# A change to a kernel

A Trainium2 kernel in raw Bass. Each change is traced through the code before it is run; then its result is given, and at the end why.

## The inputs

From the reference program:

~~~python
kernel_name = 'mk_conv_seq_d4_conv_nchw256_r2_b2a622'
~~~

The reference program's inputs, by name, type and shape:

~~~text
x: float32 [4, 128, 32, 32]
L0_conv_Wq: float32 [32, 128]
L0_conv_Wk: float32 [32, 128]
L0_conv_Wv: float32 [32, 128]
L0_conv_Wp: float32 [128, 32]
L1_conv_w1: float32 [32, 128]
L1_conv_bn1_g: float32 [32]
L1_conv_bn1_b: float32 [32]
L1_conv_bn1_m: float32 [32]
L1_conv_bn1_v: float32 [32]
L1_conv_woff: float32 [27, 32, 3, 3]
L1_conv_boff: float32 [27]
L1_conv_w2: float32 [32, 32, 3, 3]
L1_conv_dcn_b: float32 [32]
L1_conv_bn2_g: float32 [32]
L1_conv_bn2_b: float32 [32]
L1_conv_bn2_m: float32 [32]
L1_conv_bn2_v: float32 [32]
L1_conv_w3: float32 [128, 32]
L1_conv_bn3_g: float32 [128]
L1_conv_bn3_b: float32 [128]
L1_conv_bn3_m: float32 [128]
L1_conv_bn3_v: float32 [128]
L2_conv_wq: float32 [16, 128]
L2_conv_bq: float32 [16]
L2_conv_wk: float32 [16, 128]
L2_conv_bk: float32 [16]
L2_conv_wv: float32 [128, 128]
L2_conv_bv: float32 [128]
L2_conv_gamma: float32 [1, 128, 1, 1]
L3_conv_gn_w: float32 [128]
L3_conv_gn_b: float32 [128]
L3_conv_Wq: float32 [128, 128]
L3_conv_bq: float32 [128]
L3_conv_Wk: float32 [128, 128]
L3_conv_bk: float32 [128]
L3_conv_Wv: float32 [128, 128]
L3_conv_bv: float32 [128]
L3_conv_Wp: float32 [128, 128]
L3_conv_bp: float32 [128]
~~~

## The kernel

This version passes the check below. Parts that the changes do not touch are left out, as marked.

~~~python
import numpy as np
import concourse.bass as bass
from concourse import mybir
from contextlib import ExitStack
BATCH, C, H, W = 4, 128, 32, 32
N = H * W
P = 128
TILES = N // P
ROWS = P // W
HALF = 512
R = 32
QK2 = C // 8
TAPS = 9
CORNERS = 4
# ... lines 15 to 21 left out
OFFS = 3 * TAPS
TAPS_A_TURN = 3
TURNS = TAPS // TAPS_A_TURN
TR = TAPS_A_TURN * R
# ... lines 26 to 43 left out
def build(nc, x_dram, weights_dram, out_dram):
    fp32, fp32r, bf16, int32 = mybir.dt.float32, mybir.dt.float32r, mybir.dt.bfloat16, mybir.dt.int32
    ALU, ACT, X = mybir.AluOpType, mybir.ActivationFunctionType, mybir.AxisListType.X
# ... lines 47 to 49 left out
    with ctx:
# ... lines 51 to 56 left out
        def wt(name, rows=P):
            a, b = AT[name]
            return wts[0:rows, a:b]
        ident = wt("ident")
        xall = sb("xall", [P, BATCH, N])
        x3 = sb("x3", [P, N])
        h3 = sb("h3", [P, N])
        o3T = h3[:, :].rearrange("p (t c) -> p t c", c=C)
        q_stack = [sb(f"q_stack{n}", [P, N], fp32r) for n in range(2)]
        k_stack = [sb(f"k_stack{n}", [P, N], fp32r) for n in range(2)]
# ... lines 67 to 70 left out
        vT = sb("vT", [P, TILES, C + 1])
        expT = sb("expT", [P, TILES, N])
        inv0 = sb("inv0", [P, TILES])
        inv = sb("inv", [P, TILES])
        oT = sb("oT", [P, TILES, C])
        bn_std = sb("bn_std", [P, 3])
        bn_s = sb("bn_s", [P, 3])
# ... lines 78 to 83 left out
        probsT = sb("probsT", [P, N])
        at = 0
# ... lines 86 to 97 left out
        h2 = sb("h2", [P, HALF // 2])
        x2_sum = oT[:, :, :].rearrange("p t c -> p (t c)")
# ... lines 100 to 107 left out
        q3 = offs4 = sb("q3_offs4", [P, N])
        k3 = sb("k3", [P, N])
        v3T = sb("v3T", [P, TILES, C])
        u3 = sb("u3", [P, C])
# ... lines 112 to 114 left out
        neg_max3 = sb("neg_max3", [P, TILES])
        denom3 = sb("denom3", [P, TILES])
        inv3 = sb("inv3", [P, TILES])
        probs = sb("probs", [P, 2, N])
# ... lines 119 to 123 left out
        pa, pq, pc, pd = pb("pa"), pb("pq"), pb("pc"), pb("pd")
        a0, a1 = pa[:, 0:HALF], pa[:, HALF:N]
        b0, b1 = pq[:, 0:HALF], pq[:, HALF:N]
        c0, c1 = pc[:, 0:HALF], pc[:, HALF:N]
        d0, d1 = pd[:, 0:HALF], pd[:, HALF:N]
# ... lines 129 to 131 left out
        x_in = [sem(f"x_in{b}") for b in range(BATCH)]
# ... lines 133 to 148 left out
        off_mm, off_read, mask_exp = sem("off_mm"), sem("off_read"), sem("mask_exp")
# ... lines 150 to 157 left out
        w2_mm, h2_ready, w3_mm = sem("w2_mm"), sem("h2_ready"), sem("w3_mm")
        x2_added, x2_ready = sem("x2_added"), sem("x2_ready")
        qk2_mm = sem("qk2_mm")
        k2_high, k2_ready = sem("k2_high"), sem("k2_ready")
        q2_high, q2_ready = sem("q2_high"), sem("q2_ready")
        k2_copied = sem("k2_copied")
        v2_mm, v2_ready = sem("v2_mm"), sem("v2_ready")
        s2_mm, max2_done = sem("s2_mm"), sem("max2_done")
        shift2_ready, shift2_mm, shift2_done = sem("shift2_ready"), sem("shift2_mm"), sem("shift2_done")
        t2_mm, exp2_done = sem("t2_mm"), sem("exp2_done")
        o2_mm, o2_norm, tr2_mm = sem("o2_mm"), sem("o2_norm"), sem("tr2_mm")
        x3_base = sem("x3_base")
        mom_ready, g_mm = sem("mom_ready"), sem("g_mm")
        gvar_ready, gstd_ready, h3_ready = sem("gvar_ready"), sem("gstd_ready"), sem("h3_ready")
        k3_mm, k3_ready = sem("k3_mm"), sem("k3_ready")
        q3_mm, q3_ready = sem("q3_mm"), sem("q3_ready")
        v3_mm, v3_ready = sem("v3_mm"), sem("v3_ready")
        s3_mm, max3_done, exp3_done = sem("s3_mm"), sem("max3_done"), sem("exp3_done")
        inv3_done, pt_mm, pt_copied = sem("inv3_done"), sem("pt_mm"), sem("pt_copied")
        o3_mm, o3_norm, tr3_mm = sem("o3_mm"), sem("o3_norm"), sem("tr3_mm")
        x3s_ready = sem("x3s_ready")
        y_ready, y_out = sem("y_ready"), sem("y_out")
        block = ctx.enter_context(nc.Block())
        def half(h):
            return slice(h * HALF, (h + 1) * HALF)
        def tile(t):
            return slice(t * P, (t + 1) * P)
        def quarter(c, n=1):
            return slice(c * R, (c + n) * R)
        def s0_pair(b, t):
            return pa if b else (pa, pc)[t % 2]
        def shift0_bank(b, h):
            return (a0, a1)[h] if b else d0
        def v0_bank(b):
            return (c1 if b else d1)[:, 0:TILES * R]
        def e0_bank(j):
            return (b0, b1)[j % 2]
        def o0_bank(b, h):
            return c0 if b else (c0, c1)[h]
# ... lines 197 to 201 left out
            return outs_before(b) + (h + 1) * (2 if b else 1)
        def p0_bank(b, i):
            return c1 if b else (pd, pq)[i][:, :]
        def tr0_bank(b, i):
# ... lines 206 to 220 stand in the diff
            sp.dma_start(wts[:, FIRST:WIDTH], weights_dram[:, FIRST:WIDTH]).then_inc(weights_in, 16)
            for b in range(2, BATCH):
                sp.dma_start(xall[:, b, :], x_view[b]).then_inc(x_in[b], 16)
            for b in range(BATCH):
# ... lines 225 to 230 left out
            for b in range(BATCH):
                for h in range(2):
                    sp.wait_ge(y_ready, 2 * b + h + 1)
                    sp.dma_start(out_view[b, :, half(h)], y[:, half(h)]).then_inc(y_out, 16)
            sp.wait_ge(y_out, 32 * BATCH)
            for n in range(2):
                sp.wait_ge(tab_out[n], 32 * (BATCH // 2))
        @block.gpsimd
        def _(pool):
            for b in range(BATCH):
                pool.wait_ge(rows_ready, b + 1)
                pool.wait_ge(tab_out[b % 2], 32 * (b // 2) + 32)
                for t in range(TILES):
                    if b:
                        pool.wait_ge(slot_free, TILES * (b - 1) + t + 1)
                    for k in range(TAPS):
                        at = t * TAPS + k
                        nc.gpsimd.indirect_dma_start(
                            got[:, t, k, :], None, tables[b % 2],
                            bass.IndirectOffsetOnAxis(ap=rows_all[:, b, at:at + 1], axis=0)).then_inc(got_sem[t], 16)
        @block.tensor
        def _(pe):
            def l0_qk(b, h):
# ... lines 254 to 256 left out
                elif h == 0:
# ... lines 258 to 261 left out
                nc.tensor.matmul(pa[:, half(h)], wt("wqk0"), xall[:, b, half(h)], start=True, stop=True).then_inc(qk0_mm, 1)
            def l0_v(b):
# ... lines 264 to 272 left out
                for j in range(TILES):
                    last = nc.tensor.matmul(v0_bank(b)[:, j * R:(j + 1) * R], xall[:, b, tile(j)], wt("wv0"),
                                            start=True, stop=True)
                last.then_inc(v0_mm, 1)
            def scores(t, stack, pair, done):
                for h in range(2):
                    last = nc.tensor.matmul(pair[:, half(h)], q_stack[stack][0:3 * R, tile(t)],
                                            k_stack[stack][0:3 * R, half(h)], start=True, stop=True)
                last.then_inc(done, 1)
# ... lines 282 to 290 left out
            def shift_rows(h, bank, done):
                for t in range(4 * h, 4 * h + 4):
                    last = nc.tensor.matmul(bank[3 * R:4 * R, (t - 4 * h) * P:(t - 4 * h + 1) * P], shift[:, t, :],
                                            ident16[:, :], start=True, stop=True)
                last.then_inc(done, 1)
# ... lines 296 to 302 left out
            def shifted_scores(h, j, stack, bank, done):
                nc.tensor.matmul(bank, k_stack[stack][:, tile(j)], q_stack[stack][:, half(h)], start=True, stop=True)\
                    .then_inc(done, 1)
# ... lines 306 to 314 left out
            def l0_values(b, h, g):
# ... lines 316 to 323 left out
                for n in range(2):
                    j = 2 * g + n
                    last = nc.tensor.matmul(o0_bank(b, h)[2 * R * n:2 * R * (n + 1), :], vT0[:, j, :], expT[:, j, half(h)],
                                            start=g == 0, stop=g == TILES // 2 - 1)
                if g == TILES // 2 - 1:
                    last.then_inc(o0_mm, 1)
            def l0_out(b, i):
                tiles = out_tiles(b, i)
                pe.wait_ge(o4_copied, 2 * b + tiles[0] // 4 + 1)
                if b:
                    pe.wait_ge(x1_ready, outs_before(b) + i)
                    pe.wait_ge(v0_ready, min(b + 2, BATCH))
                    pe.wait_ge(tab_copied, 3 * b)
                for n, t in enumerate(tiles):
                    last = nc.tensor.matmul(p0_bank(b, i)[:, 2 * n * P:2 * n * P + P + 1], o4[:, tile(t)], wt("wp0"),
                                            start=True, stop=True)
                last.then_inc(p0_mm, 1)
            def l0_turn(b, i):
                pe.wait_ge(n0_done, outs_before(b) + i + 1)
                for n, t in enumerate(out_tiles(b, i)):
                    last = nc.tensor.transpose(tr0_bank(b, i)[:, tile(n)], on4[:, t, :], ident)
                last.then_inc(tr0_mm, 1)
            def l1_conv1(b, h):
# ... lines 347 to 349 left out
                if b and h == 0:
                    pe.wait_ge(off_read, b)
                if b and h:
                    pe.wait_ge(cells_done, 2 * CORNERS * b + CORNERS)
                nc.tensor.matmul(conv1_bank(b, h), wt("w1"), xall[:, b, half(h)], start=True, stop=True).then_inc(conv1_mm, 1)
            def l1_table(b, n):
                if n == 0:
                    pe.wait_ge(cells_done, 2 * CORNERS * b + 2 * CORNERS)
                    pe.wait_ge(v0_ready, min(b + 2, BATCH) if b else 1)
                if b or n:
                    pe.wait_ge(tab_copied, 3 * b + n)
                for k in PIECES[n]:
                    last = nc.tensor.transpose(c1[:, k % 4 * P:(k % 4 + 1) * P], strided[:, k, :], ident)
                last.then_inc(tab_mm, 1)
            def l1_offsets(b, h):
# ... lines 365 to 367 left out
                for n, (oy, ox) in enumerate(PLACES):
                    last = nc.tensor.matmul(conv1_bank(b, h)[quarter(n), :], wt("woff")[:, quarter(n)],
                                            cells[:, h * H // 2 + oy:(h + 1) * H // 2 + oy, ox:ox + W],
                                            start=True, stop=True)
                last.then_inc(off4_mm, 1)
            def l1_offsets_turn(b):
                pe.wait_ge(off4_copied, 2 * b + 2)
                for t in range(TILES):
                    last = nc.tensor.matmul(d0[:, t * OFFS:(t + 1) * OFFS], offs4[:, tile(t)], wt("osum"),
                                            start=True, stop=True)
                last.then_inc(off_mm, 1)
            def l1_turn(b, t):
# ... lines 380 to 382 left out
                if b and t == 0:
                    pe.wait_ge(h2_ready, b)
                if b or t:
                    pe.wait_ge(st_copied, TILES * b + t)
                for g in range(TURNS):
                    last = nc.tensor.transpose(d1[0:TR, g * P:(g + 1) * P], samples[:, t % 2, g * TR:(g + 1) * TR], ident)
# ... lines 389 to 394 stand in the diff
                                                samplesT[:, g, c * N // 4:(c + 1) * N // 4],
                                                start=g == 0, stop=g == TURNS - 1)
                last.then_inc(w2_mm, 1)
            def l1_conv3(b):
                pe.wait_ge(h2_ready, b + 1)
# ... lines 400 to 469 stand in the diff
                nc.tensor.matmul(c1[:, 0:C], wt("wvT3"), wt("wp3"), start=True, stop=True)
                nc.tensor.matmul(c1[:, C:C + 1], wt("wp3"), wt("bv3"), start=True, stop=True).then_inc(setup_pe, 1)
            def l3_groups(b):
                pe.wait_ge(mom_ready, b + 1)
# ... lines 474 to 520 stand in the diff
                    l0_qk(0, h)
                l0_v(0)
                for t in range(6):
                    l0_scores(0, t)
# ... lines 525 to 634 left out
            def between():
                b = BATCH - 1
# ... lines 637 to 644 left out
                for t in range(4, TILES):
                    l1_turn(0, t)
            def second_begin(b):
                for h in range(2):
# ... lines 649 to 655 stand in the diff
                for j in range(TILES):
                    l2_shifted(b, 0, j)
                    if j == 1:
                        l2_scores(b, 6)
# ... lines 660 to 678 left out
                l2_values(b, 7)
                l2_turn(b, 1)
                l3_groups(b)
                for h in range(2):
# ... lines 683 to 698 stand in the diff
                        second_begin(b + 1)
                    l3_values(b, t)
                    if more and t == 5:
                        l1_conv2(b + 1)
# ... lines 703 to 705 left out
            for b in range(1, BATCH):
# ... lines 707 to 711 left out
            for b in range(BATCH):
                second_step(b)
        @block.scalar
        def _(act):
            def copy(to, bank):
                return nc.scalar.activation(to, bank, ACT.Copy)
            def load_table(function, n):
                nc.scalar.activation(table_load[:, n:n + 1], wt("ones"), function)
            def l0_qk(b, h):
# ... lines 721 to 723 left out
                nc.scalar.activation(q_stack[b % 2][0:2 * R, half(h)], pa[0:2 * R, half(h)], ACT.Copy, scale=float(R) ** -0.5)\
                    .then_inc(q0_high, 1)
                copy(k_stack[b % 2][quarter(0), half(h)], pa[quarter(3), half(h)])
                copy(k_stack[b % 2][quarter(2), half(h)], pa[quarter(2), half(h)]).then_inc(k0_high, 1)
            def l0_v(b):
# ... lines 729 to 731 left out
                copy(vT0[:, :, 0:R], v0_bank(b).rearrange("p (j r) -> p j r", r=R)).then_inc(v0_ready, 1)
            def l0_shift(b, h):
                act.wait_ge(shift0_mm, 2 * b + h + 1)
                copy(q_stack[b % 2][quarter(3), half(h)], shift0_bank(b, h)[quarter(3), :]).then_inc(shift0_done, 1)
            def l0_exp(b, h, j):
# ... lines 737 to 739 left out
                nc.scalar.activation(expT[:, j, half(h)], e0_bank(j), ACT.Exp).then_inc(exp0_done, 1)
            def l0_values(b, h):
# ... lines 742 to 744 left out
                copy(o4[:, half(h)], o0_bank(b, h)).then_inc(o4_copied, 1)
            def l1_cells(b, h):
# ... lines 747 to 749 left out
                for c in range(CORNERS):
                    dy, dx = c // 2, c % 2
                    at = slice(1 - dy + h * H // 2, 1 - dy + (h + 1) * H // 2)
                    nc.scalar.activation(cells[quarter(c), at, 1 - dx:1 - dx + W],
                                         conv1_bank(b, h)[quarter(c), :].rearrange("p (a b) -> p a b", b=W), ACT.Relu,
                                         bias=bn_t[quarter(c), 0:1], scale=bn_s[quarter(c), 0:1]).then_inc(cells_done, 1)
            def l1_table(b, n):
# ... lines 757 to 760 left out
                copy(tabS[:, b % 2, first:first + chunks, :],
                     c1[:, 0:chunks * P].rearrange("p (k d) -> p k d", d=P)).then_inc(tab_copied, 1)
            def l1_offsets(b, h):
                act.wait_ge(off4_mm, 2 * b + h + 1)
                nc.scalar.activation(offs4[:, half(h)], conv1_bank(b, h), ACT.Identity, bias=wt("boff"))\
                    .then_inc(off4_copied, 1)
            def l1_mask(b):
                act.wait_ge(off_read, b + 1)
                nc.scalar.activation(mexp[:, :, :], offs[:, :, YX:OFFS], ACT.Exp, scale=-1.0).then_inc(mask_exp, 1)
            def l1_turn(b, t):
                act.wait_ge(st_mm, TILES * b + t + 1)
                copy(samplesT[:, :, tile(t)], d1[0:TR, 0:TURNS * P].rearrange("p (g n) -> p g n", g=TURNS))\
                    .then_inc(st_copied, 1)
            def l1_conv2(b):
                act.wait_ge(w2_mm, b + 1)
                nc.scalar.activation(h2[:, :], d1[:, 0:N // 4], ACT.Relu, bias=bn_t[:, 1:2], scale=bn_s[:, 1:2])\
                    .then_inc(h2_ready, 1)
            def l1_end(b, h):
                act.wait_ge(x2_added, 2 * b + h + 1)
                nc.scalar.activation(xall[:, b, half(h)], x2_sum[:, half(h)], ACT.Relu, bias=bn_t[:, 2:3])\
                    .then_inc(x2_ready, 1)
# ... lines 782 to 794 stand in the diff
                    act.wait_ge(h3_ready, 2 * b)
# ... lines 796 to 802 stand in the diff
                        act.wait_ge(o0_mm, 2 * BATCH)
# ... lines 804 to 810 stand in the diff
            def l3_deviation(b):
                act.wait_ge(gvar_ready, b + 1)
                nc.scalar.activation(gstd[:, :], gvar[:, :], ACT.Sqrt).then_inc(gstd_ready, 1)
            def l3_residual(b):
                act.wait_ge(mom_ready, b + 1)
                if b:
                    act.wait_ge(y_out, 32 * b)
                nc.scalar.activation(y[:, :], x3[:, :], ACT.Identity, bias=bp3s[:, :], scale=2.0 ** -0.5)\
# ... lines 819 to 843 stand in the diff
                l0_v(0)
                l0_shift(0, 0)
                for j in range(TILES):
                    l0_exp(0, 0, j)
# ... lines 848 to 867 left out
            def first_step(b):
                more, before = b + 1 < BATCH, b >= 2
# ... lines 870 to 913 left out
            def between():
                b = BATCH - 1
# ... lines 916 to 925 left out
                l1_turn(0, 6)
                l1_turn(0, 7)
            def second_begin(b):
                for h in range(2):
# ... lines 930 to 936 stand in the diff
                    l2_exp(b, 0, j)
                l2_shift(b, 1)
                for j in range(TILES):
# ... lines 940 to 946 left out
                load_table(ACT.Exp, 2 * b + 1)
                l3_residual(b)
                for h in range(2):
                    l3_k(b, h)
# ... lines 951 to 965 stand in the diff
                        for h in range(2):
                            l1_end(b + 1, h)
                    if more and t == 7:
                        second_begin(b + 1)
                l3_values(b, TILES - 1)
            for h in range(2):
                act.dma_start(xall[:, 0, half(h)], x_view[0, :, half(h)]).then_inc(x0_in[h], 16)
            act.dma_start(xall[:, 1, :], x_view[1]).then_inc(x_in[1], 16)
            act.wait_ge(setup_dve, 1)
            nc.scalar.activation(bn_std[:, :], bn_std[:, :], ACT.Sqrt).then_inc(setup_sqrt, 1)
            load_table(ACT.Exp, 2 * BATCH)
# ... lines 977 to 979 left out
            for b in range(1, BATCH):
# ... lines 981 to 986 left out
            for b in range(BATCH):
                second_step(b)
        @block.vector
        def _(dve):
            def low_part(stack, c, bank, at, h, before, op, done):
                nc.vector.scalar_tensor_tensor(stack[quarter(c), half(h)], bank[quarter(at), half(h)], before,
                                               stack[quarter(at), half(h)].bitcast(fp32), op, ALU.subtract)\
                    .then_inc(done, 1)
            def maximum(t, pair, done):
                nc.vector.tensor_reduce(neg_max[:, t:t + 1], pair[:, :], axis=X, op=ALU.max, negate=True)\
                    .then_inc(done, 1)
# ... lines 998 to 1004 left out
            def l0_qk(b, h):
                dve.wait_ge(q0_high, 2 * b + h + 1)
                low_part(q_stack[b % 2], 2, pa, 1, h, float(R) ** -0.5, ALU.mult, q0_ready)
                dve.wait_ge(k0_high, 2 * b + h + 1)
                low_part(k_stack[b % 2], 1, pa, 2, h, 0.0, ALU.add, k0_ready)
# ... lines 1010 to 1012 left out
            def l0_norm(b, i):
# ... lines 1014 to 1016 left out
                bank = p0_bank(b, i).rearrange("p (t c) -> p t c", c=2 * P)
# ... lines 1018 to 1022 left out
            def l0_add(b, i):
# ... lines 1024 to 1026 left out
                nc.vector.tensor_tensor(own, tr0_bank(b, i), own, ALU.add).then_inc(x1_ready, 1)
            def l1_rows(b):
                dve.wait_ge(off_mm, b + 1)
                nc.vector.tensor_copy(offs[:, :, :], d0[:, 0:TILES * OFFS].rearrange("p (t k) -> p t k", k=OFFS))\
                    .then_inc(off_read, 1)
# ... lines 1032 to 1036 left out
                nc.vector.tensor_scalar(low[:, :, :], yx[:, :, :], 0.5, ROUND, ALU.add, ALU.add)
# ... lines 1038 to 1040 left out
                nc.vector.scalar_tensor_tensor(rows_all[:, b, :].rearrange("p (t k) -> p t k", k=TAPS),
                                               low[:, :, 0:TAPS], float(CELLS), low[:, :, TAPS:YX],
                                               ALU.mult, ALU.add).then_inc(rows_ready, 1)
            def l1_corners(b):
                nc.vector.scalar_tensor_tensor(frac[:, :, :], yx[:, :, :], 1.0, low[:, :, :], ALU.add, ALU.subtract)
                dve.drain()
                nc.vector.tensor_scalar(rest[:, :, :], frac[:, :, :], -1.0, 1.0, ALU.mult, ALU.add)
                dve.wait_ge(mask_exp, b + 1)
                nc.vector.tensor_scalar(mask[:, :, :], mexp[:, :, :], 1.0, None, ALU.add)
# ... lines 1050 to 1052 left out
                for dy, part in enumerate((rest, frac)):
                    nc.vector.tensor_tensor(wy[:, dy, :, :], part[:, :, 0:TAPS], mask[:, :, :], ALU.mult)
                dve.drain()
                to = corner_w[:, b, :, :].rearrange("p t (k c) -> p t k c", c=CORNERS)
                for c in range(CORNERS):
                    nc.vector.tensor_tensor(to[:, :, :, c], wy[:, c // 2, :, :], (rest, frac)[c % 2][:, :, TAPS:YX], ALU.mult)
                dve.drain()
            def l1_weigh(b, t):
                dve.wait_ge(got_sem[t], 16 * TAPS * (b + 1))
                nc.vector.tensor_tensor(weighed[:, :, :].rearrange("p k (c r) -> p (k c) r", r=R),
                                        got[:, t, :, :].rearrange("p k (c r) -> p (k c) r", r=R),
                                        corner_w[:, b, t, :].rearrange("p (k a) -> p k a", a=1)
                                        .to_broadcast([P, TAPS * CORNERS, R]), ALU.mult).then_inc(slot_free, 1)
# ... lines 1066 to 1068 left out
            def l1_add(b, t):
                if TILES * b + t >= 2:
                    dve.wait_ge(st_mm, TILES * b + t - 1)
                nc.vector.tensor_tensor(weighed[:, :, 0:2 * R], weighed[:, :, 0:2 * R], weighed[:, :, 2 * R:4 * R], ALU.add)
                dve.drain()
                nc.vector.tensor_tensor(samples[:, t % 2, :].rearrange("p (k r) -> p k r", r=R), weighed[:, :, 0:R],
                                        weighed[:, :, R:2 * R], ALU.add).then_inc(sample_ready, 1)
                dve.drain()
            def l1_samples(b, t):
                l1_weigh(b, t)
# ... lines 1079 to 1097 stand in the diff
            def l2_end(b, h):
# ... lines 1099 to 1105 stand in the diff
                nc.vector.tensor_tensor(gbv2[:, :], wt("bv2"), wt("gamma"), ALU.mult)
                nc.vector.tensor_scalar(bq3s[:, :], wt("bq3"), float(C) ** -0.5, None, ALU.mult)
                dve.wait_ge(setup_act, 1)
                nc.vector.tensor_scalar(bp3s[:, :], c1[:, C:C + 1], wt("bp3"), 2.0 ** -0.5, ALU.add, ALU.mult)\
                    .then_inc(setup_act, 1)
            def l3_moments(b):
# ... lines 1112 to 1114 left out
                nc.vector.scalar_tensor_tensor(mom[:, 1:2], mom[:, 0:1], mom[:, 0:1], mom[:, 1:2], ALU.mult, ALU.add)\
                    .then_inc(mom_ready, 1)
            def l3_variance(b):
                dve.wait_ge(g_mm, b + 1)
                nc.vector.tensor_copy(gmom[:, :], b1[:, 0:2])
                dve.drain()
                nc.vector.tensor_scalar(gsq[:, :], gmom[:, 0:1], gmom[:, 0:1], EPS, ALU.mult, ALU.subtract)
                dve.drain()
                nc.vector.tensor_tensor(gvar[:, :], gmom[:, 1:2], gsq[:, :], ALU.subtract).then_inc(gvar_ready, 1)
            def l3_norm(b):
# ... lines 1125 to 1127 left out
                nc.vector.tensor_tensor(gscale[:, :], gscale[:, :], wt("gn_w"), ALU.mult)
                dve.drain()
                nc.vector.tensor_tensor(gbias[:, :], gmom[:, 0:1], gscale[:, :], ALU.mult)
                dve.drain()
                nc.vector.tensor_tensor(gbias[:, :], wt("gn_b"), gbias[:, :], ALU.subtract)
                dve.drain()
                for h in range(2):
                    nc.vector.tensor_scalar(h3[:, half(h)], x3[:, half(h)], gscale[:, :], gbias[:, :], ALU.mult, ALU.add)\
                        .then_inc(h3_ready, 1)
            def l3_q(b, h):
                dve.wait_ge(q3_mm, 2 * b + h + 1)
                nc.vector.tensor_scalar(q3[:, half(h)], pa[:, half(h)], float(C) ** -0.5, bq3s[:, :], ALU.mult, ALU.add)\
# ... lines 1140 to 1146 stand in the diff
                nc.vector.reciprocal(inv3[:, t:t + 1], denom3[:, t:t + 1]).then_inc(inv3_done, 1)
            def l3_end(b, h):
# ... lines 1149 to 1155 stand in the diff
                    l0_qk(0, h)
                for t in range(4):
                    l0_max(0, t)
                shift_parts(0, shift0_ready)
# ... lines 1160 to 1177 left out
            def first_step(b):
                more, before = b + 1 < BATCH, b >= 2
# ... lines 1180 to 1210 left out
            def between():
                l1_weigh(0, 4)
                l1_add(0, 4)
                l1_rows(BATCH - 1)
# ... lines 1215 to 1218 left out
                l1_corners(BATCH - 1)
# ... lines 1220 to 1224 left out
            def second_step(b):
                more = b + 1 < BATCH
# ... lines 1227 to 1252 left out
                l2_end(b, 1)
                l3_moments(b)
                l3_variance(b)
                l3_norm(b)
# ... lines 1257 to 1269 stand in the diff
                        for h in range(2):
                            l1_end(b + 1, h)
                    if more and t == 7:
                        second_begin(b + 1)
# ... lines 1274 to 1278 left out
            nc.vector.memset(vT[:, :, C:C + 1], 1.0)
            dve.wait_ge(weights0_in, 16)
            nc.vector.tensor_scalar(bn_std[:, :], wt("bn_v"), EPS, None, ALU.add).then_inc(setup_dve, 1)
            nc.vector.tensor_copy(ident16[:, :], ident)
            for n in range(2):
                nc.vector.tensor_copy(k_stack[n][quarter(3), :], wt("ones")[quarter(3), :].to_broadcast([R, N]))
            dve.wait_ge(setup_sqrt, 1)
            nc.vector.reciprocal(bn_s[:, :], bn_std[:, :])
            dve.drain()
            nc.vector.tensor_tensor(bn_s[:, :], bn_s[:, :], wt("bn_g"), ALU.mult)
            dve.drain()
            nc.vector.tensor_tensor(bn_t[:, :], wt("bn_m"), bn_s[:, :], ALU.mult)
            dve.drain()
            nc.vector.tensor_tensor(bn_t[:, :], wt("bn_b"), bn_t[:, :], ALU.subtract)
            dve.drain()
            nc.vector.scalar_tensor_tensor(bn_t[:, 1:2], bn_s[:, 1:2], wt("dcn_b"), bn_t[:, 1:2], ALU.mult,
                                           ALU.add).then_inc(setup_dve, 1)
            first_image()
            for b in range(1, BATCH):
# ... lines 1298 to 1302 left out
            for b in range(BATCH):
                second_step(b)
def pack(a):
# ... lines 1306 to 1329 left out
    to = np.zeros((CORNERS, R, 4, R), np.float32)
# ... lines 1331 to 1374 left out
~~~

## The check

Each version is built for the chip and then run in the instruction-level simulator with its race detector on. The run must end, and the outputs must be finite and agree with the reference within bounds. A version can fail by a data race, a semaphore race, a deadlock, NaN or inf, wrong values, a read of memory that it has not written, or a refusal by the build. The simulator fills memory that was never written with NaN and refuses most reads of bytes that still belong to an earlier tile. The race detector takes semaphore waits and drains, with what follows from them, as order. Queue order serves between TensorE's matmuls and transposes, except in the row-tile case below; on another engine it does not order a compute instruction's write after an earlier compute instruction's read, whatever the distance. It also counts as data races, when nothing orders them, two engines on one PSUM bank and 32-partition quadrant, reads included; two matmuls from different row tiles of one tiling mode into one bank and quadrant; and two Pool instructions in which different Q7 cores both read or both write the same 16 partitions, the cores being counted from each operand's start partition. A wait on an engine's compute instruction covers its earlier compute instructions. Most reads of SBUF or PSUM bytes last written under another tensor's name are refused, padding included.

## Change 1, to the kernel above

~~~diff
--- before.py
+++ after.py
@@ -206,15 +206,42 @@
             return c1[:, 0:2 * P] if b else (c0, c1)[i]
         def conv1_bank(b, h):
             return d0 if b else (d0, d1)[h]
-        def s2_pair(b, t):
-            return (pa, pc)[t % 2] if b else pa
-        def e2_bank(h, j):
-            return (b0, b1)[j % 2] if h == 0 else (b0, b1, a0)[j % 3]
-        def e_free(h, j):
+        LAST = BATCH - 1
+        def w3_banks(b):
+            return pc if b else pa
+        def v2_bank(b, h):
+            return b1 if b else (c0, c1)[h]
+        def s2_pair(b):
+            return pc if b else pa
+        def shift2_bank(b, h):
+            if b == 0:
+                return (b1, c1)[h]
+            return c1 if b == LAST and h else d1
+        def e2_bank(b, h, j):
+            if b == 0:
+                return (b0, b1)[j % 2] if h == 0 else (b0, b1, a0)[j % 3]
+            return (b1, d1)[j % 2] if b == LAST else b1
+        def e_free(b, h, j):
+            if b:
+                return max(TILES * h + j - (b == LAST), 0)
             return {(0, 0): 0, (0, 1): 0, (1, 0): TILES - 1, (1, 1): TILES, (1, 2): 0}.get(
                 (h, j), TILES * h + j + 1 - (2, 3)[h])
-        def o2_bank(t):
-            return (a1, c0, d0)[t % 3][:, 0:C + 1]
+        def o2_bank(b, t):
+            return ((c0, c1)[t % 2] if b else (a1, c0, d0)[t % 3])[:, 0:C + 1]
+        def tr2_bank(b, h):
+            return (b1, c0)[h] if b else (c1, b0)[h]
+        def k3_banks(b):
+            return pc if b == LAST else pa
+        def v3_bank(b, h):
+            return (b0, b1)[h] if b == LAST else b0
+        def s3_pair(b, t):
+            return (pa, pc)[t % 2] if b == LAST else pa
+        def pt_bank(b, g):
+            return (b0, b1)[g] if b == LAST else b0
+        def o3_bank(b, t):
+            return ((d0, d1)[t % 2] if b == LAST else d0)[:, 0:C]
+        def tr3_bank(b, h):
+            return (b0, b1)[h] if b == LAST else b0
         @block.sync
         def _(sp):
             sp.dma_start(wts[:, 0:FIRST], weights_dram[:, 0:FIRST]).then_inc(weights0_in, 16)
@@ -389,6 +416,8 @@
                 last.then_inc(st_mm, 1)
             def l1_conv2(b):
                 pe.wait_ge(st_copied, TILES * b + TILES)
+                if b >= 2:
+                    pe.wait_ge(shift2_done, 2 * b)
                 for g in range(TURNS):
                     for c in range(4):
                         last = nc.tensor.matmul(d1[quarter(c), 0:N // 4], wt("w2", TR)[:, g * R:(g + 1) * R],
@@ -400,70 +429,79 @@
                 if b == 0:
                     pe.wait_ge(shift0_done, 2 * BATCH)
                 else:
-                    pe.wait_ge(exp3_done, TILES * b - 1)
+                    pe.wait_ge(mom_ready, b)
                 for c in (0, 2, 1, 3):
                     if c == 1:
                         pe.wait_ge(w3_mm, 4 * b + 2)
-                    nc.tensor.matmul(pa[:, c * N // 4:(c + 1) * N // 4], wt("w3")[quarter(c), :], h2[quarter(c), :],
+                    nc.tensor.matmul(w3_banks(b)[:, c * N // 4:(c + 1) * N // 4], wt("w3")[quarter(c), :], h2[quarter(c), :],
                                      start=True, stop=True).then_inc(w3_mm, 1)
             def l2_qk(b, h):
                 pe.wait_ge(x2_ready, 2 * b + h + 1)
-                nc.tensor.matmul(pa[:, half(h)], wt("wqk2"), xall[:, b, half(h)], start=True, stop=True).then_inc(qk2_mm, 1)
-            def l2_v(b):
+                nc.tensor.matmul(s2_pair(b)[:, half(h)], wt("wqk2"), xall[:, b, half(h)], start=True, stop=True).then_inc(qk2_mm, 1)
+            def l2_v(b, h):
                 pe.wait_ge(x2_ready, 2 * b + 2)
                 if b == 0:
                     pe.wait_ge(tab_copied, 3 * BATCH)
                     pe.wait_ge(o4_copied, 2 * BATCH)
+                elif h:
+                    pe.wait_ge(v2_ready, 2 * b + 1)
                 else:
-                    pe.wait_ge(exp3_done, TILES * b)
-                for j in range(TILES):
-                    last = nc.tensor.matmul(pc[:, tile(j)], xall[:, b, tile(j)], wt("wv2"), start=True, stop=True)
+                    pe.wait_ge(gvar_ready, b)
+                for j in range(4):
+                    last = nc.tensor.matmul(v2_bank(b, h)[:, tile(j)], xall[:, b, tile(4 * h + j)], wt("wv2"),
+                                            start=True, stop=True)
                 last.then_inc(v2_mm, 1)
             def l2_scores(b, t):
                 if t == 0:
                     pe.wait_ge(k2_ready, 2 * b + 2)
                     pe.wait_ge(k2_copied, 2 * b + 2)
                     pe.wait_ge(q2_ready, 2 * b + 2)
-                if b == 0 and t:
-                    pe.wait_ge(max2_done, t)
-                if b and t == 1:
-                    pe.wait_ge(v2_ready, b + 1)
-                if b and t >= 2:
-                    pe.wait_ge(max2_done, TILES * b + t - 1)
-                scores(t, 0, s2_pair(b, t), s2_mm)
+                else:
+                    pe.wait_ge(max2_done, TILES * b + t)
+                scores(t, 0, s2_pair(b), s2_mm)
             def l2_shift(b, h):
-                if h == 0 and b:
-                    pe.wait_ge(y_ready, 2 * b)
                 pe.wait_ge(shift2_ready, 2 * b + h + 1)
                 if h:
                     pe.wait_ge(max2_done, TILES * b + TILES)
-                    pe.wait_ge(v2_ready, b + 1)
-                shift_rows(h, (b1, c1)[h], shift2_mm)
+                    pe.wait_ge(v2_ready, 2 * b + 2)
+                    pe.wait_ge(shift2_done, 2 * b + 1)
+                elif b:
+                    pe.wait_ge(h2_ready, b + 1)
+                shift_rows(h, shift2_bank(b, h), shift2_mm)
             def l2_shifted(b, h, j):
                 if j == 0:
                     pe.wait_ge(shift2_done, 2 * b + h + 1)
-                if e_free(h, j):
-                    pe.wait_ge(exp2_done, 2 * TILES * b + e_free(h, j))
-                shifted_scores(h, j, 0, e2_bank(h, j), t2_mm)
+                    pe.wait_ge(v2_ready, 2 * b + 2)
+                if e_free(b, h, j):
+                    pe.wait_ge(exp2_done, 2 * TILES * b + e_free(b, h, j))
+                shifted_scores(h, j, 0, e2_bank(b, h, j), t2_mm)
             def l2_values(b, t):
                 if t % 4 == 0:
                     pe.wait_ge(exp2_done, 2 * TILES * b + TILES * (t // 4 + 1))
-                if t >= 3:
-                    pe.wait_ge(o2_norm, TILES * b + t - 2)
-                if t == 1 and b == 0:
-                    pe.wait_ge(v2_ready, 1)
-                if t == 2 and b == 0:
-                    pe.wait_ge(off_read, BATCH)
+                if t == 0:
+                    pe.wait_ge(v2_ready, 2 * b + 2)
+                if b == 0:
+                    if t >= 3:
+                        pe.wait_ge(o2_norm, t - 2)
+                    if t == 2:
+                        pe.wait_ge(off_read, BATCH)
+                else:
+                    if t == 0:
+                        pe.wait_ge(max2_done, TILES * b + TILES)
+                    if t == 1:
+                        pe.wait_ge(shift2_done, 2 * b + 1 + (b == LAST))
+                    if t >= 2:
+                        pe.wait_ge(o2_norm, TILES * b + t - 1)
                 for j in range(TILES):
-                    last = nc.tensor.matmul(o2_bank(t), expT[:, j, tile(t)], vT[:, j, :], start=j == 0, stop=j == TILES - 1)
+                    last = nc.tensor.matmul(o2_bank(b, t), expT[:, j, tile(t)], vT[:, j, :], start=j == 0, stop=j == TILES - 1)
                 last.then_inc(o2_mm, 1)
             def l2_turn(b, h):
                 pe.wait_ge(o2_norm, TILES * b + 4 * h + 4)
                 if h == 0:
                     pe.wait_ge(shift2_done, 2 * b + 2)
-                bank = (c1, b0)[h]
+                    pe.wait_ge(exp2_done, 2 * TILES * (b + 1))
                 for t in range(4):
-                    last = nc.tensor.transpose(bank[:, tile(t)], oT[:, 4 * h + t, :], ident)
+                    last = nc.tensor.transpose(tr2_bank(b, h)[:, tile(t)], oT[:, 4 * h + t, :], ident)
                 last.then_inc(tr2_mm, 1)
             def l3_weights():
                 pe.wait_ge(tab_copied, 3)
@@ -474,47 +512,65 @@
                 nc.tensor.matmul(b1[:, 0:2], wt("gavg"), mom[:, :], start=True, stop=True).then_inc(g_mm, 1)
             def l3_k(b, h):
                 pe.wait_ge(h3_ready, 2 * b + h + 1)
-                nc.tensor.matmul(pc[:, half(h)], wt("wk3"), h3[:, half(h)], start=True, stop=True).then_inc(k3_mm, 1)
+                if b and b < LAST:
+                    pe.wait_ge(exp3_done, TILES * b)
+                nc.tensor.matmul(k3_banks(b)[:, half(h)], wt("wk3"), h3[:, half(h)], start=True, stop=True).then_inc(k3_mm, 1)
             def l3_q(b, h):
                 pe.wait_ge(h3_ready, 2 * b + h + 1)
+                if b < LAST:
+                    pe.wait_ge(k3_ready, 2 * b + h + 1)
+                else:
+                    pe.wait_ge(exp3_done, TILES * b)
                 nc.tensor.matmul(pa[:, half(h)], wt("wq3"), h3[:, half(h)], start=True, stop=True).then_inc(q3_mm, 1)
             def l3_v(b, h):
-                pe.wait_ge(h3_ready, 2 * b + h + 1)
-                for j in range(4 * h, 4 * h + 4):
-                    last = nc.tensor.matmul(pq[:, tile(j)], h3[:, tile(j)], u3[:, :], start=True, stop=True)
+                pe.wait_ge(h3_ready, 2 * b + 2)
+                if b < LAST and h:
+                    pe.wait_ge(v3_ready, 2 * b + 1)
+                elif b:
+                    pe.wait_ge(y_ready, 2 * b)
+                for j in range(4):
+                    last = nc.tensor.matmul(v3_bank(b, h)[:, tile(j)], h3[:, tile(4 * h + j)], u3[:, :], start=True, stop=True)
                 last.then_inc(v3_mm, 1)
             def l3_scores(b, t):
                 if t == 0:
                     pe.wait_ge(q3_ready, 2 * b + 2)
                     pe.wait_ge(k3_ready, 2 * b + 2)
-                if t >= 2:
+                elif b < LAST:
+                    pe.wait_ge(exp3_done, TILES * b + t)
+                elif t >= 2:
                     pe.wait_ge(exp3_done, TILES * b + t - 1)
-                pair = (pa, pc)[t % 2]
-                for h in range(2):
-                    last = nc.tensor.matmul(pair[:, half(h)], q3[:, tile(t)], k3[:, half(h)], start=True, stop=True)
+                for h in range(2):
+                    last = nc.tensor.matmul(s3_pair(b, t)[:, half(h)], q3[:, tile(t)], k3[:, half(h)], start=True, stop=True)
                 last.then_inc(s3_mm, 1)
-            def l3_turn(b, t):
+            def l3_turn(b, t, g):
                 pe.wait_ge(exp3_done, TILES * b + t + 1)
+                copies = 2 * (TILES * b + t) + g - (b == LAST)
                 if t == 0:
                     pe.wait_ge(v3_ready, 2 * b + 2)
-                else:
-                    pe.wait_ge(pt_copied, TILES * b + t)
-                for j in range(TILES):
-                    last = nc.tensor.transpose(pq[:, tile(j)], probs[:, t % 2, tile(j)], ident)
+                if t or (g and b < LAST):
+                    pe.wait_ge(pt_copied, copies)
+                for j in range(4):
+                    last = nc.tensor.transpose(pt_bank(b, g)[:, tile(j)], probs[:, t % 2, tile(4 * g + j)], ident)
                 last.then_inc(pt_mm, 1)
             def l3_values(b, t):
-                pe.wait_ge(pt_copied, TILES * b + t + 1)
-                if t:
+                pe.wait_ge(pt_copied, 2 * (TILES * b + t) + 2)
+                if b < LAST and t:
                     pe.wait_ge(o3_norm, TILES * b + t)
+                elif b == LAST:
+                    if t >= 2:
+                        pe.wait_ge(o3_norm, TILES * b + t - 1)
+                    elif t:
+                        pe.wait_ge(exp2_done, 2 * TILES * BATCH)
                 for j in range(TILES):
-                    last = nc.tensor.matmul(d0[:, 0:C], probsT[:, tile(j)], v3T[:, j, :], start=j == 0, stop=j == TILES - 1)
+                    last = nc.tensor.matmul(o3_bank(b, t), probsT[:, tile(j)], v3T[:, j, :], start=j == 0, stop=j == TILES - 1)
                 last.then_inc(o3_mm, 1)
             def l3_end(b, h):
                 pe.wait_ge(o3_norm, TILES * b + 4 * h + 4)
-                pe.wait_ge(pt_copied, TILES * b + TILES)
-                bank = (b0, b1)[h]
+                pe.wait_ge(pt_copied, 2 * TILES * (b + 1))
+                if b < LAST and h:
+                    pe.wait_ge(y_ready, 2 * b + 1)
                 for t in range(4):
-                    last = nc.tensor.transpose(bank[:, tile(t)], o3T[:, 4 * h + t, :], ident)
+                    last = nc.tensor.transpose(tr3_bank(b, h)[:, tile(t)], o3T[:, 4 * h + t, :], ident)
                 last.then_inc(tr3_mm, 1)
             def first_image():
                 for h in range(2):
@@ -649,7 +705,8 @@
                     l2_qk(b, h)
             def second_step(b):
                 more = b + 1 < BATCH
-                l2_v(b)
+                for h in range(2):
+                    l2_v(b, h)
                 for t in range(6):
                     l2_scores(b, t)
                 l2_shift(b, 0)
@@ -683,16 +740,16 @@
                     l3_k(b, h)
                 for h in range(2):
                     l3_q(b, h)
-                l3_v(b, 0)
+                for h in range(2):
+                    l3_v(b, h)
                 l3_scores(b, 0)
-                l3_v(b, 1)
-                l3_scores(b, 1)
                 for t in range(TILES):
-                    l3_turn(b, t)
+                    for g in range(2):
+                        l3_turn(b, t, g)
                     if more and 1 <= t < 6:
                         l1_turn(b + 1, t + 2)
-                    if t + 2 < TILES:
-                        l3_scores(b, t + 2)
+                    if t + 1 < TILES:
+                        l3_scores(b, t + 1)
                     if more and t == 6:
                         l1_conv3(b + 1)
                     if more and t == 7:
@@ -782,13 +839,13 @@
             def l2_qk(b, h):
                 act.wait_ge(qk2_mm, 2 * b + h + 1)
                 for to, at in ((q_stack[0], slice(0, 2 * R)), (k_stack[0], quarter(2))):
-                    nc.scalar.activation(to[at, half(h)], pa[at, half(h)], ACT.Identity, bias=wt("bqk2")[at, :])\
+                    nc.scalar.activation(to[at, half(h)], s2_pair(b)[at, half(h)], ACT.Identity, bias=wt("bqk2")[at, :])\
                         .then_inc(k2_high if to is k_stack[0] else q2_high, 1)
-                nc.scalar.activation(k_stack[0][quarter(0), half(h)], pa[quarter(3), half(h)], ACT.Identity,
+                nc.scalar.activation(k_stack[0][quarter(0), half(h)], s2_pair(b)[quarter(3), half(h)], ACT.Identity,
                                      bias=wt("bqk2")[quarter(3), :]).then_inc(k2_copied, 1)
-            def l2_v(b):
-                act.wait_ge(v2_mm, b + 1)
-                copy(vT[:, :, 0:C], pc[:, :].rearrange("p (j c) -> p j c", c=C)).then_inc(v2_ready, 1)
+            def l2_v(b, h):
+                act.wait_ge(v2_mm, 2 * b + h + 1)
+                copy(vT[:, 4 * h:4 * h + 4, 0:C], v2_bank(b, h).rearrange("p (j c) -> p j c", c=C)).then_inc(v2_ready, 1)
             def l2_base(b):
                 act.wait_ge(x2_ready, 2 * b + 2)
                 if b:
@@ -796,7 +853,7 @@
                 nc.scalar.activation(x3[:, :], xall[:, b, :], ACT.Identity, bias=gbv2[:, :]).then_inc(x3_base, 1)
             def l2_shift(b, h):
                 act.wait_ge(shift2_mm, 2 * b + h + 1)
-                copy(q_stack[0][quarter(3), half(h)], (b1, c1)[h][quarter(3), :]).then_inc(shift2_done, 1)
+                copy(q_stack[0][quarter(3), half(h)], shift2_bank(b, h)[quarter(3), :]).then_inc(shift2_done, 1)
             def l2_exp(b, h, j):
                 if j == 0:
                     if b == 0:
@@ -804,7 +861,7 @@
                     else:
                         act.wait_ge(o2_mm, TILES * (b - 1) + 4 * h + 4)
                 act.wait_ge(t2_mm, 2 * TILES * b + TILES * h + j + 1)
-                nc.scalar.activation(expT[:, j, half(h)], e2_bank(h, j), ACT.Exp).then_inc(exp2_done, 1)
+                nc.scalar.activation(expT[:, j, half(h)], e2_bank(b, h, j), ACT.Exp).then_inc(exp2_done, 1)
             def l3_weights():
                 act.wait_ge(setup_pe, 1)
                 copy(u3[:, :], c1[:, 0:C]).then_inc(setup_act, 1)
@@ -819,25 +876,25 @@
                     .then_inc(x3s_ready, 1)
             def l3_k(b, h):
                 act.wait_ge(k3_mm, 2 * b + h + 1)
-                nc.scalar.activation(k3[:, half(h)], pc[:, half(h)], ACT.Identity, bias=wt("bk3")).then_inc(k3_ready, 1)
+                nc.scalar.activation(k3[:, half(h)], k3_banks(b)[:, half(h)], ACT.Identity, bias=wt("bk3")).then_inc(k3_ready, 1)
             def l3_v(b, h):
                 act.wait_ge(v3_mm, 2 * b + h + 1)
-                copy(v3T[:, 4 * h:4 * h + 4, :], pq[:, half(h)].rearrange("p (j c) -> p j c", c=C)).then_inc(v3_ready, 1)
+                copy(v3T[:, 4 * h:4 * h + 4, :], v3_bank(b, h).rearrange("p (j c) -> p j c", c=C)).then_inc(v3_ready, 1)
             def l3_exp(b, t):
                 act.wait_ge(max3_done, TILES * b + t + 1)
                 if t >= 2:
-                    act.wait_ge(pt_mm, TILES * b + t - 1)
-                nc.scalar.activation(probs[:, t % 2, :], (pa, pc)[t % 2][:, :], ACT.Exp, bias=neg_max3[:, t:t + 1],
+                    act.wait_ge(pt_mm, 2 * (TILES * b + t - 1))
+                nc.scalar.activation(probs[:, t % 2, :], s3_pair(b, t)[:, :], ACT.Exp, bias=neg_max3[:, t:t + 1],
                                      accum_out=denom3[:, t:t + 1]).then_inc(exp3_done, 1)
-            def l3_turn(b, t):
-                act.wait_ge(pt_mm, TILES * b + t + 1)
-                if t:
+            def l3_turn(b, t, g):
+                act.wait_ge(pt_mm, 2 * (TILES * b + t) + g + 1)
+                if t and g == 0:
                     act.wait_ge(o3_mm, TILES * b + t)
-                copy(probsT[:, :], pq[:, :]).then_inc(pt_copied, 1)
+                copy(probsT[:, half(g)], pt_bank(b, g)).then_inc(pt_copied, 1)
             def l3_values(b, t):
                 act.wait_ge(o3_mm, TILES * b + t + 1)
                 act.wait_ge(inv3_done, TILES * b + t + 1)
-                nc.scalar.activation(o3T[:, t, :], d0[:, 0:C], ACT.Copy, scale=inv3[:, t:t + 1]).then_inc(o3_norm, 1)
+                nc.scalar.activation(o3T[:, t, :], o3_bank(b, t), ACT.Copy, scale=inv3[:, t:t + 1]).then_inc(o3_norm, 1)
             def first_image():
                 for h in range(2):
                     l0_qk(0, h)
@@ -930,7 +987,8 @@
                     l2_qk(b, h)
             def second_step(b):
                 more = b + 1 < BATCH
-                l2_v(b)
+                for h in range(2):
+                    l2_v(b, h)
                 l2_base(b)
                 l2_shift(b, 0)
                 for j in range(TILES):
@@ -951,15 +1009,15 @@
                 for h in range(2):
                     l3_v(b, h)
                 l3_exp(b, 0)
-                l3_exp(b, 1)
                 for t in range(TILES):
                     if t:
                         l3_values(b, t - 1)
-                    l3_turn(b, t)
+                    for g in range(2):
+                        l3_turn(b, t, g)
                     if more and 1 <= t < 6:
                         l1_turn(b + 1, t + 2)
-                    if t + 2 < TILES:
-                        l3_exp(b, t + 2)
+                    if t + 1 < TILES:
+                        l3_exp(b, t + 1)
                     if more and t == 5:
                         l1_conv2(b + 1)
                     if more and t == 6:
@@ -1079,19 +1137,19 @@
                 l1_add(b, t)
             def l1_end(b, h):
                 dve.wait_ge(w3_mm, 4 * b + 3 + h)
-                nc.vector.scalar_tensor_tensor(x2_sum[:, half(h)], pa[:, half(h)], bn_s[:, 2:3], xall[:, b, half(h)],
+                nc.vector.scalar_tensor_tensor(x2_sum[:, half(h)], w3_banks(b)[:, half(h)], bn_s[:, 2:3], xall[:, b, half(h)],
                                                ALU.mult, ALU.add).then_inc(x2_added, 1)
             def l2_qk(b, h):
                 dve.wait_ge(q2_high, 2 * b + h + 1)
-                low_part(q_stack[0], 2, pa, 1, h, wt("bqk2")[quarter(1), :], ALU.add, q2_ready)
+                low_part(q_stack[0], 2, s2_pair(b), 1, h, wt("bqk2")[quarter(1), :], ALU.add, q2_ready)
                 dve.wait_ge(k2_high, 2 * b + h + 1)
-                low_part(k_stack[0], 1, pa, 2, h, wt("bqk2")[quarter(2), :], ALU.add, k2_ready)
+                low_part(k_stack[0], 1, s2_pair(b), 2, h, wt("bqk2")[quarter(2), :], ALU.add, k2_ready)
             def l2_max(b, t):
                 dve.wait_ge(s2_mm, TILES * b + t + 1)
-                maximum(t, s2_pair(b, t), max2_done)
+                maximum(t, s2_pair(b), max2_done)
             def l2_values(b, t):
                 dve.wait_ge(o2_mm, TILES * b + t + 1)
-                bank = o2_bank(t)
+                bank = o2_bank(b, t)
                 nc.vector.reciprocal(inv[:, t:t + 1], bank[:, C:C + 1])
                 dve.drain()
                 nc.vector.tensor_scalar(oT[:, t, :], bank[:, 0:C], inv[:, t:t + 1], None, ALU.mult).then_inc(o2_norm, 1)
@@ -1099,7 +1157,7 @@
                 if h == 0:
                     dve.wait_ge(x3_base, b + 1)
                 dve.wait_ge(tr2_mm, 2 * b + h + 1)
-                nc.vector.scalar_tensor_tensor(x3[:, half(h)], (c1, b0)[h], wt("gamma"), x3[:, half(h)], ALU.mult, ALU.add)
+                nc.vector.scalar_tensor_tensor(x3[:, half(h)], tr2_bank(b, h), wt("gamma"), x3[:, half(h)], ALU.mult, ALU.add)
                 dve.drain()
                 nc.vector.bn_stats(stats[:, h, :], x3[:, half(h)])
             def l3_weights():
@@ -1140,7 +1198,7 @@
                     .then_inc(q3_ready, 1)
             def l3_max(b, t):
                 dve.wait_ge(s3_mm, TILES * b + t + 1)
-                nc.vector.tensor_reduce(neg_max3[:, t:t + 1], (pa, pc)[t % 2][:, :], axis=X, op=ALU.max, negate=True)\
+                nc.vector.tensor_reduce(neg_max3[:, t:t + 1], s3_pair(b, t)[:, :], axis=X, op=ALU.max, negate=True)\
                     .then_inc(max3_done, 1)
             def l3_inverse(b, t):
                 dve.wait_ge(exp3_done, TILES * b + t + 1)
@@ -1149,7 +1207,7 @@
                 if h == 0:
                     dve.wait_ge(x3s_ready, b + 1)
                 dve.wait_ge(tr3_mm, 2 * b + h + 1)
-                nc.vector.scalar_tensor_tensor(y[:, half(h)], (b0, b1)[h], 2.0 ** -0.5, y[:, half(h)], ALU.mult, ALU.add)\
+                nc.vector.scalar_tensor_tensor(y[:, half(h)], tr3_bank(b, h), 2.0 ** -0.5, y[:, half(h)], ALU.mult, ALU.add)\
                     .then_inc(y_ready, 1)
             def first_image():
                 for h in range(2):
@@ -1257,13 +1315,12 @@
                 for h in range(2):
                     l3_q(b, h)
                 l3_max(b, 0)
-                l3_max(b, 1)
                 for t in range(TILES):
                     l3_inverse(b, t)
                     if more and t < 5:
                         l1_weigh(b + 1, t + 3)
-                    if t + 2 < TILES:
-                        l3_max(b, t + 2)
+                    if t + 1 < TILES:
+                        l3_max(b, t + 1)
                     if more and t < 5:
                         l1_add(b + 1, t + 3)
                     if more and t == 6:
~~~

### Trace

1. The hunks in order.
 - Bank helpers: `LAST` = 3 and per-image functions for w3, v2, s2, shift2, e2, o2, tr2, k3, v3, s3, pt, o3, tr3.
 - Tensor `l1_conv2`: new `shift2_done` wait. `l1_conv3`: bank `pc` for b>0, wait `mom_ready`.
 - Tensor level 2: `l2_qk` moves to `pc`; `l2_v` is split in halves (`v2_mm`, `v2_ready` count 2 per image); scores use one pair; shift, shifted, values and turn get new waits.
 - Tensor level 3: k, q, v, scores; the turn is split in halves (`pt_mm`, `pt_copied` count 16 per image); values and end.
 - Tensor loops: scores run one tile ahead instead of two.
 - Scalar: same banks, halves of `vT` and `probsT`, new `pt_mm` counts, one exp ahead.
 - Vector: same banks, one `l3_max` ahead.

2. `l1_conv2`: d1 is written on all four quadrants. `shift_rows` writes only `bank[3 * R:4 * R]`, quadrant 3, and for b=1,2 that bank is d1. Could `l1_turn(b+1, ...)` collide there? It writes `d1[0:TR]` with TR = 96, quadrants 0 to 2, and the Trainium skill's PSUM page says that different quadrants of one bank may be accessed together. The four-quadrant conv2 waits `shift2_done, 2 * b`, all shifts of images 0 to b-1. In the other direction, `l2_shift` with h=0 waits `h2_ready, b + 1`, so conv2's bank has been read.

3. `l1_conv3(b)`, b=1: pc was used in image 0 by v2 (c0, c1), shift (c1), o2 (c0) and tr2 (c1). `mom_ready` ≥ 1 follows the Vector reads of o2 and tr2; the Scalar reads of v2 and shift were waited for by `l2_shift` and `l2_turn`. For b=2,3 the last users of pc were scores, o2 and tr2, with Vector reads before the moments. Row tiles: c=0 goes to c0, c=2 to c1, then c=1 waits `w3_mm, 4 * b + 2`, so no two row tiles meet in a bank.

4. `l2_qk` on pc: half h is written after `x2_ready, 2b+h+1`, which follows `x2_added` for the same half. Where Scalar and Vector read the same quadrant, the q2_high and k2_high chain orders them. Scores t=0 wait for k2_ready, k2_copied and q2_ready; t≥1 wait `max2_done, 8b+t`, exactly the previous tile's read.

5. `l2_v`, b≥1: both halves in b1. The previous reader is `gmom` from b1 before `gvar_ready` ≥ b; half 1 waits `v2_ready` 2b+1. Image b-1 < LAST puts v3, pt and tr3 in b0, so nothing later touched b1. `vT` is overwritten after `v2_mm`, which covers the earlier Tensor reads. Every column still gets written: 4h to 4h+3 for h=0,1.

6. Shifted scores. b=1: e2 is b1 alone; `e_free` gives 8h+j, so (0,0) has no exp wait, only `shift2_done` 2b+1 and `v2_ready` 2b+2; (0,3) waits 3; (1,0) waits 8; (1,7) waits 15. Each is every earlier exp. b=3: banks b1, d1; (0,1) has no exp wait, but `shift2_done, 2b+1` at j=0 frees d1; (1,0) waits 7, the exp of j=6 in b1; (1,1) waits 8, j=7 in d1. Shift (3,1) goes to c1 after `max2_done` 32. All reuse is covered. For b=0 the table is the old one.

7. Values. b≥1 alternates c0, c1. t=0 waits all maxima; t=1 on the last image waits `shift2_done` 2b+2, since c1 held its shift; t=2 waits o2_norm 8b+1, t=7 waits 8b+6, always the read of tile t-2. The turn: h=0 in b1 after `exp2_done, 16(b+1)`; h=1 in c0 after o2_norm 8b+8, past tile 6. For b=0, c1 follows the shift and b0 follows the exps.

8. Could these stricter waits deadlock? Values(1) needs shift (3,1) already issued, `l2_turn(b, 0)` needs all sixteen shifted products issued, and lag one needs the Scalar queue not to place an `l1_turn` ahead of an exp that the Tensor queue waits for before that `l1_turn`. The deciding order is in left-out lines 660 to 678 and 940 to 946. Printed lines show the Scalar queue doing exps of h=0, the shift, then the header of another loop over `range(TILES)`, and nothing printed contradicts the Tensor queue following it. This remains the open point.

9. k, q, v. b=0: k3 in pa; the latest readers were the maxima, a0 exps (turn waits) and a1 norms, all before h3_ready. Last: k in pc, whose o2 and tr2 reads precede h3; q in pa waits exp3_done 24. v: b0 twice with `v3_ready` 2b+1 between; first use waits `y_ready` 2b. Last h=1 in b1: tr2 and gmom were read before h3.

10. Level 3 loop, b=1. Scores t wait `exp3_done, 8+t`: exp of t-1, itself after its maximum. Turn (0,0) waits v3_ready; (0,1) waits pt_copied 17, (1,0) 18, (7,1) 31: each the previous copy of b0. b=3: (0,0) and (0,1) use b0 and b1 with v3_ready 8; (1,0) waits 49, the copy of (0,0) in b0; (7,1) waits 62, the copy of (6,1). Scalar exp t≥2 waits `pt_mm` 2(8b+t-1), both turns of tile t-2, the same `probs` slot. `probsT` half 0 waits o3_mm of t-1 and half 1 follows it; values wait both copies.

11. Loop cycles: at t, Tensor does turns, `l1_turn`, scores t+1, then values t; Scalar does values t-1, both turns, `l1_turn`, exp t+1; Vector does inverse t, max t+1. Turn (t,1) needs the copy of (t,0), which needs o3_mm of t-1, issued earlier. conv2 and conv3 at t=6 need Scalar's conv2 at t=5; `second_begin` at t=7 needs `l1_end` at t=6. No cycle appears.

12. o3: d0 for b<3, one norm between; last image alternates d0 and d1, t=1 waiting exp2_done 64, t=2 o3_norm 25. End: pt_copied 16(b+1) frees b0 and b1; non-last h=1 waits `y_ready` 2b+1, which Vector gives after half 0 alone.

13. Operands: outputs stay within one bank; Scalar and Vector read PSUM legally, each with one PSUM tensor. Changed counters are each raised by one engine, and the printed waits use the new counts.

14. Weighing: the riskiest new access is the shift in d1 beside the next image's sample transposes, closed by `d1[0:TR]` leaving quadrant 3 free and by conv2's `shift2_done` wait. No printed place fails. The remaining doubt is a stall from the reduced lag in left-out interleavings. The forecast is a pass.

Verdict before the run: it passes the check (chance of passing: 76 in 100).

### Result

The version passed the check.

## Why change 1 passed

A near version deadlocked:

~~~text
DeadlockException: Deadlock detected!
simulate(): machine quiescent with 8 timeline(s) still parked — deadlock:
  Core 0: DVE waits for PE, PE waits for DVE.
  Core 0: DVE is stuck at I-5207 (TensorReduce, kernel.py:1201): s3_mm (Sem195) is 2 and must be >= 3. PE I-2056 (Matmult, kernel.py:543) would add 1, but comes 5 instructions after I-2050, where PE is stuck; 29 more instructions would add to it.
  Core 0: PE is stuck at I-2050 (EventSemaphore, just before kernel.py:415): sample_ready (Sem157) is 11 and must be >= 12. DVE I-5211 (TensorTensor, kernel.py:1132) would add 1, but comes 3 instructions after I-5207, where DVE is stuck; 20 more instructions would add to it.
[cut]
~~~

From that version to this one:

~~~diff
--- before.py
+++ after.py
@@ -1316,11 +1316,10 @@
                     l3_q(b, h)
                 l3_max(b, 0)
-                l3_max(b, 1)
                 for t in range(TILES):
                     l3_inverse(b, t)
                     if more and t < 5:
                         l1_weigh(b + 1, t + 3)
-                    if t + 2 < TILES:
-                        l3_max(b, t + 2)
+                    if t + 1 < TILES:
+                        l3_max(b, t + 1)
                     if more and t < 5:
                         l1_add(b + 1, t + 3)
~~~

The easiest place to break is the loop where level 3 of one image shares the Tensor and Vector queues with the sampling of the next. Tensor now issues `l3_scores(b, t + 1)` at trip t, after `l1_turn(b + 1, t + 2)`. Vector must keep the same lag, because `l1_add(b + 1, t + 3)` stands behind `l3_max` in its queue.

In this version, at t=0, Vector needs only scores 1, which Tensor issues in trip 0. It then issues the add for sample tile 3, which Tensor's `l1_turn(b + 1, 3)` needs at t=1. The same holds for each later trip.

The near version kept `l3_max(b, 1)` ahead of the loop and `l3_max(b, t + 2)` inside it. With b=0, Vector at t=0 therefore waited for scores 2: `s3_mm` is 2 and must be >= 3. Tensor, at t=1, stood before those scores in `l1_turn(1, 3)`: `sample_ready` is 11 and must be >= 12, which is 8 + 3 + 1. The missing add follows the stuck maximum by 3 instructions, and the missing Matmult follows Tensor's wait by 5.

The rule, from the code and message: two in-order queues must not each put the other's producer behind its own wait. In the kernel before the change, scores also ran two ahead, so scores 2 came at t=0, before `l1_turn(1, 3)`.

On a chip. No chip run of this version is shown, and a pass in the simulator leaves that open.

The trace in hindsight. The forecast was right. Step 11 decided liveness, but its Vector order, "inverse t, max t+1", leaves out `l1_weigh` and `l1_add`, so the cycle through `sample_ready` was never tested.

Step 8 is false in "The deciding order is in left-out lines" as regards lag one: the three level 3 loops are printed. Its question looked at the Scalar queue, while the near version's cycle was Vector against Tensor.

Step 11 is false in "conv2 and conv3 at t=6": Tensor issues `l1_conv2` under `t == 5`, and only `l1_conv3` at t=6.

The bank and count arithmetic of steps 2 to 7, 9, 10 and 12 recounts correctly. The pass settles, in the simulator, the stall doubted in steps 8 and 14.

To carry over. When a change shortens how far ahead one engine issues scores, set the consuming engine's queue beside it trip by trip, including the other image's work interleaved there, and check that no wait's producer stands behind a wait of the other queue that needs work behind the first wait.
